# A change to a kernel

A Trainium2 kernel in raw Bass. Each change is traced through the code before it is run; then its result is given, and at the end why.

## The inputs

The reference program's inputs, by name, type and shape:

~~~text
L0_attn_x: float32 [4, 1024, 512]
L0_attn_qkv_w: float32 [1536, 512]
L0_attn_qkv_norm_w: float32 [512]
L0_attn_proj_w: float32 [512, 512]
L0_attn_proj_norm_w: float32 [512]
L0_attn_norm_w: float32 [512]
L0_attn_s: float32 [16]
L0_ffn_w_gate: float32 [2048, 512]
L0_ffn_w_up: float32 [2048, 512]
L0_ffn_w_down: float32 [512, 2048]
~~~

## The kernel

This version passes the check below. Parts that the changes do not touch are left out, as marked.

~~~python
import numpy as np
import concourse.bass as bass
from concourse import mybir
F32, F16, U32, I32 = mybir.dt.float32, mybir.dt.float16, mybir.dt.uint32, mybir.dt.int32
ALU = mybir.AluOpType
ACT = mybir.ActivationFunctionType
AX = mybir.AxisListType
P = 128
D = 512
KT = D // P
HEADS, HD = 16, 32
HPG = P // HD
GROUPS = HEADS // HPG
BATCH, SEQ = 4, 1024
TOK = BATCH * SEQ
BLK = 512
TPB = BLK // P
BPB = SEQ // BLK
NBLK = TOK // BLK
HALF = 2 * P
HID = 2048
HT = HID // P
NQ = 4
HPQ = HT // NQ
STEPS = 2 * GROUPS
SMALL = 280
LN_EPS, RMS_EPS, OUT_EPS = 1e-5, float(np.finfo(np.float32).eps), 1e-6
MAGIC = 1.5 * 2.0 ** 23
LEAST = 1e-12
X_SCALE = 2.0 ** 10
H_SCALE = 2.0 ** 9
QKV_SCALE = 2.0 ** -4
SCORE_SCALE = 2.0 ** -20
QL_SCALE = 2.0 ** -24
OUT_UNIT = 2.0 ** 32
class Count:
    def __init__(self, nc, name, per, before=0):
        self.sem, self.per, self.before = nc.alloc_semaphore(name), per, before
    def at(self, blk, k):
        if isinstance(blk, int):
            return self.before + self.per * blk + k
        return blk * self.per + (self.before + k)
# ... lines 43 to 46 left out
        after, last = s == GROUPS, s + 1 == STEPS
# ... lines 48 to 61 left out
DVE_KINDS = ("Q", "K", "V", "KT", "KV", "SC", "O", "ZT", "PJ", "D", "TX", "TH", "NA", "NR", "ST", "XN", "U", "WA", "WT", "RD",
             "HX", "FT", "QN", "SS", "SO", "HD", "WN")
def halves_late(seq):
    out, kept = [], []
    def needs(it, low):
        if it[0] == "U" or low[0] == "SL" and it[0] == "SC" or low == ("SL", *it[1:]):
            return True
        return low[0] == "UL" and it[0] == "D" and low[1] < HPQ * (it[1] + 1)
# ... lines 70 to 78 left out
TILES = [[(kind, h) for h in range(HPQ * q, HPQ * (q + 1)) for kind in ("G", "U")] for q in range(NQ)]
DOWN = [[("D", q, c) for c in range(TPB)] for q in range(NQ)]
def mix(q):
    return [x for n in range(TPB) for x in (*TILES[q][2 * n:2 * n + 2], DOWN[q - 1][n])]
def schedule():
    last = STEPS - 1
    return halves_late(attention(iter(TILES[0] + mix(1) + mix(2) + TILES[3] + DOWN[2] + DOWN[3]),
                                 lambda s: (1, 1, 1, 1, int(s < last)), 2))
def first_schedule():
    quarters = lambda kind, n: [(kind, n, i) for i in range(4)]
    hidden = lambda n: [(kind, n, i) for i in range(4) for kind in ("WH", "WC")]
    at = {
        ("G", 0): [("EL", 0), ("S4", 0), *quarters("WA", 0), ("N4", 0), ("SA", 0), ("WT", 0), ("FX", 0), ("FX", 1),
                   *quarters("WA", 1), ("FX", 2), ("FX", 3), ("EM", 0), ("MS", 0), ("WT", 1), *hidden(0), ("WL", 2),
                   *hidden(1), ("WL", 3), ("SA", 1)],
        ("U", 0): [("QN", 0)],
        ("G", 1): [("SA", 2)],
        ("U", 1): [("SA", 3), *quarters("WA", 2), ("SS", 0)],
        ("G", 2): [("WT", 2), ("SO", 0), *quarters("WA", 3)],
        ("U", 2): [*hidden(2), ("RD", 0), ("WL", 4)],
        ("G", 3): [("WT", 3), ("UM", 0), ("RD", 1)],
        ("U", 3): [*hidden(3), ("UM", 1), ("WL", 5), ("RD", 2)],
        ("G", 4): [("HX", 0), ("HX", 1), ("RD", 3)],
        ("U", 4): [("HX", 2), ("HX", 3), ("UM", 2), *quarters("WA", 4)],
        ("G", 5): [("FT", 0), ("FT", 1), ("SA", 4)],
        ("U", 5): [("FT", 2), ("FT", 3), ("UM", 3), ("TB", 0)],
        ("G", 6): [("WT", 4), *hidden(4), ("WL", 6)],
        ("U", 6): [("SO", 1), ("RD", 4), ("HD", 0), ("WN", 0)],
        ("G", 7): [*quarters("WA", 5)],
        ("U", 7): [("UM", 4)],
    }
    rest = ("-", 0)
    later = []
    for n in range(5, len(PIECES)):
        later += [*quarters("WA", n) * (n > 5), rest, rest, ("WT", n), rest, *hidden(n), ("WL", n + 2)]
    later = iter([x for x in later if x[1] < len(PIECES)])
    fill = iter(TILES[0] + TILES[1] + DOWN[0] + TILES[2] + DOWN[1] + TILES[3] + DOWN[2] + DOWN[3])
    seq = [next(fill) for _ in range(16)]
    out = [x for it in seq for x in at.pop(it, []) + [it]]
    for it in attention(fill, lambda s: (0, 1, 1, int(s == STEPS - 1), 1), 0):
        out.append(it)
        for unit in later:
            out.append(unit)
            if unit[0] not in ("WH", "WL"):
                break
    out = halves_late([it for it in out if it != rest])
    assert not at, at
    for q in range(NQ):
        for kind, it in (("gate", ("G", HPQ * q)), ("up", ("U", HPQ * q)), ("down", ("D", q, 0))):
            assert out.index(("WC", PIECES.index((kind, q)), 3)) < out.index(it), (kind, q)
    return out
PIECES = [("gate", 0), ("up", 0), ("gate", 1), ("up", 1), ("down", 0), ("gate", 2), ("up", 2), ("down", 1),
          ("gate", 3), ("up", 3), ("down", 2), ("down", 3)]
SEQUENCE = schedule()
SEQUENCE_0 = first_schedule()
POOL_TERNARY = 2
DVE_PIECES = 2
FIRST_HEADS = 3
FIRST = {"TX": "FX", "TH": "FT"}
N_SHARED = 4
def y_adds(blk):
    return [it for it in (SEQUENCE_0 if isinstance(blk, int) else SEQUENCE) if it[0] in ("D", "PJ")]
def pooled(blk):
    kinds = ("V", "Q", "K", "KT", "KV", "ZT", "PJ", "TX", "TH", "D", "FX", "FT", "WT", "SO")
    return [it for it in (SEQUENCE_0 if isinstance(blk, int) else SEQUENCE) if it[0] in kinds]
assert len(pooled(None)) % N_SHARED == 0
assert pooled(0)[-N_SHARED:] == pooled(None)[-N_SHARED:] and y_adds(0)[-N_SHARED:] == y_adds(None)[-N_SHARED:]
def build(nc, x, qkv_t, proj_t, gate_t, up_t, down_t, qn_w, on_w, pn_w, s_row, s_part, out):
    def sb(name, shape, dt):
        return nc.alloc_sbuf_tensor(name, shape, dt)
# ... lines 149 to 167 left out
    k_parts = sb("k_parts", [P, 2, HALF], F16)
    q_stack, k_stack = (sb(n, [3 * HD, HPG, HALF], F16) for n in ("q_stack", "k_stack"))
    ql = sb("ql", [P, 2, HALF], F32)
    kl = sb("kl", [P, HALF], F32)
# ... lines 172 to 186 left out
    mask = sb("mask", [P, HEADS, P], F32)
    lam_q = sb("lam_q", [P, GROUPS, P], F32)
    lam_k = sb("lam_k", [P, GROUPS, P], F32)
# ... lines 190 to 195 left out
    def table(*shape):
        start = used[0]
        used[0] += int(np.prod(shape))
        assert used[0] <= SMALL
        flat = small[:, start:used[0]]
        return flat if len(shape) == 1 else flat.rearrange("p (a b) -> p a b", a=shape[0])
# ... lines 202 to 223 left out
    banks = [nc.alloc_psum_tensor(f"bank{n}", [P, 512], F32) for n in range(8)]
    b_gate, b_up, b_sc, b_o = banks[0], banks[1], banks[2], banks[3]
    shared = banks[4:8]
    def bank_of(it, blk):
        order = pooled(blk)
        key = (FIRST[it[0]], it[1]) if ahead(blk) and it[0] in FIRST else it
        return shared[(order.index(key) - len(order)) % N_SHARED]
    def ahead(blk):
        return isinstance(blk, int) and blk < 0
    C = lambda name, per, before=0: Count(nc, name, per, before)
# ... lines 234 to 244 left out
    po = {k: C("pool_" + k, n, b) for k, n, b in (("RS", 2, 0), ("R", 2, 0))}
    ld_x = [C(f"ld_x{n}", 32) for n in range(2)]
    ld_y, st_y = C("ld_y", 16), C("st_y", 64, 16)
    stacked = {k: C("stacked_" + k, 3 * 16 * STEPS) for k in ("Q", "K")}
    def sem(name):
        return nc.alloc_semaphore(name)
    ld_qn, ld_on, ld_first = sem("ld_qn"), sem("ld_on"), [sem(f"ld_first{c}") for c in range(TPB)]
    ld_tab, ld_proj = sem("ld_tab"), sem("ld_proj")
    ld_qkv = [sem(f"ld_qkv{n}") for n in range(KT)]
    ld_piece = [sem(f"ld_piece{n}") for n in range(2)]
    s_ident, s_pool, s_arg, s_exp, s_mask, s_tab = (sem(n) for n in (
        "ident", "pool_chain", "exponents", "exp", "masked", "tables"))
    s_pro, s_sum, s_tern, s_red, s_scale, s_whi, s_ones, s_abs, s_clip = (sem(n) for n in (
        "pro_chain", "beta_sum", "ternary", "piece_max", "piece_scale", "piece_hi",
        "beta_total", "beta_part", "clipped"))
    s_inverse, s_clip_pool, s_total = sem("beta_inverse"), sem("clipped_pool"), sem("beta_read")
    s_spread, s_allmax = sem("piece_max_spread"), sem("piece_max_read")
    s_var0, s_rs0 = sem("first_variance"), sem("first_scale")
    s_wlo = {"dve": sem("piece_lo_dve"), "pool": sem("piece_lo_pool")}
    dram = {"gate": gate_t, "up": up_t, "down": down_t}
    def slot(n):
        return stage[:, n % 2, :, :]
    def piece_parts(n, i):
        kind, q = PIECES[n]
        if kind == "down":
            return [w[:, HPQ * q + i, :] for w in wd]
        h = HPQ * q + i
        return [w[:, :, P * h:P * (h + 1)] for w in (wg if kind == "gate" else wu)]
    def piece_raw(n, i):
        return slot(n)[:, i, :] if PIECES[n][0] == "down" else slot(n)[:, :, P * i:P * (i + 1)]
    def cut(n, quarters=4):
        if n < DVE_PIECES:
            return s_wlo["dve"], 4 * n + quarters
        return s_wlo["pool"], 4 * (n - DVE_PIECES) + quarters
    def raw(c):
        if c < KT:
            w = wd[1 - c // 2][:, :, :].rearrange("p i n -> p (i n)").bitcast(F32)
            return w[:, 3 * D * (c % 2):3 * D * (c % 2 + 1)], wq[:, c, :]
        return arena[:, 6144:8192], wp[:, :, :].rearrange("p k n -> p (k n)")
    def x_tile(blk, c):
        return x_late[:, c % 2, :] if ahead(blk) and c >= 2 else xin[:, c % 2, :]
    def shared_free(it, blk):
# ... lines 287 to 293 left out
        kind, k = other[0], other[1] + 1
        if kind == "WT":
            return s_allmax, k
        if kind == "SO":
            return s_total, k
        if kind in ("FX", "FT"):
            cnt = ve["TX" if kind == "FX" else "TH"]
            return cnt.sem, cnt.at(-1, k)
        if kind in ("D", "PJ"):
# ... lines 303 to 305 left out
        return cnt.sem, cnt.at(blk, k - (cnt.per if wrapped else 0))
    def tensor_item(e, it, blk):
        kind = it[0]
        if kind in ("V", "Q", "K", "KT", "KV", "ZT", "PJ", "TX", "TH", "D"):
            free = shared_free(it, blk)
            if free:
                e.wait_ge(*free)
            bank = bank_of(it, blk)
        def products(dst, lhs, rhs, start=True, stop=True):
            for n, (a, b) in enumerate(zip(lhs, rhs)):
                last = e.matmul(dst, a, b, start=start and n == 0, stop=stop and n == len(lhs) - 1)
            return last
        if kind == "V":
            c = it[1]
            if c == 0 and isinstance(blk, int):
                e.wait_ge(s_tern, KT)
            e.wait_ge(ve["TH"].sem, ve["TH"].at(blk, c + 1 - 4))
            t = slice(P * c, P * (c + 1))
            products(bank[:, :], [ht[n][:, k, t] for k in range(KT) for n in range(2)],
                     [wq[:, k, 2 * D:3 * D] for k in range(KT) for n in range(2)]).then_inc(pe["V"].sem, 1)
        elif kind in ("Q", "K"):
            s = it[1]
            a, j = divmod(s, GROUPS)
            if (kind, s) == ("Q", 0) and isinstance(blk, int):
                e.wait_ge(s_tern, KT)
            e.wait_ge(ve["TH"].sem, ve["TH"].at(blk, 2 * a + 2 - 4))
            f = (D if kind == "K" else 0) + P * j
            products(bank[:, 0:HALF], [wq[:, k, f:f + P] for k in range(KT) for n in range(2)],
                     [ht[n][:, k, HALF * a:HALF * (a + 1)] for k in range(KT) for n in range(2)])\
                .then_inc(pe[kind].sem, 1)
        elif kind == "KT":
            s = it[1]
            e.wait_ge(ve["K"].sem, ve["K"].at(blk, s + 1))
            for c in range(2):
                last = e.transpose(bank[:, P * c:P * (c + 1)], kl[:, P * c:P * (c + 1)], ident[:, :])
            last.then_inc(pe["KT"].sem, 1)
        elif kind == "SC":
            _, s, c = it
            e.wait_ge(ve["K"].sem, ve["K"].at(blk, s + 1))
            e.wait_ge(stacked["Q"].sem, stacked["Q"].at(blk, 48 * (s + 1)))
# ... lines 346 to 354 left out
            e.wait_ge(ve["KT"].sem, ve["KT"].at(blk, s + 1))
# ... lines 356 to 361 left out
        elif kind == "O":
# ... lines 363 to 372 left out
            for h in range(HPG):
                f = slice(P * j + HD * h, P * j + HD * (h + 1))
                last = products(b_o[:, P * c + HD * h:P * c + HD * (h + 1)],
                                [smp[0][:, h, :], smp[0][:, h, :], smp[1][:, h, :]],
                                [v[n][:, c, f] for n in (0, 1, 0)], start=False, stop=h == HPG - 1)
            last.then_inc(pe["O"].sem, 1)
        elif kind == "ZT":
            c = it[1]
            e.wait_ge(ve["ZN"].sem, ve["ZN"].at(blk, c + 1))
            for k in range(KT):
                last = e.transpose(bank[:, P * k:P * (k + 1)], o[:, c % 2, P * k:P * (k + 1)], ident[:, :])
            last.then_inc(pe["ZT"].sem, 1)
        elif kind == "PJ":
            c = it[1]
            if c == 0 and isinstance(blk, int):
                e.wait_ge(s_tern, KT + 1)
            e.wait_ge(ve["Z"].sem, ve["Z"].at(blk, c + 1))
            products(bank[:, :], [z[n][:, k, :] for k in range(KT) for n in range(2)],
                     [wp[:, k, :] for k in range(KT) for n in range(2)]).then_inc(pe["PJ"].sem, 1)
        elif kind in ("TX", "TH"):
            c = it[1]
            made = ve["XN" if kind == "TX" else "H"]
            e.wait_ge(made.sem, made.at(blk, c + 1))
            for k in range(KT):
                last = e.transpose(bank[:, P * k:P * (k + 1)], x_tile(blk, c)[:, P * k:P * (k + 1)], ident[:, :])
            last.then_inc(pe[kind].sem, 1)
        elif kind in ("G", "U"):
            h = it[1]
            if (kind, h) == ("G", 0):
                e.wait_ge(ve["TX"].sem, ve["TX"].at(blk, 0))
            if isinstance(blk, int):
                e.wait_ge(*cut(PIECES.index(("gate" if kind == "G" else "up", h // HPQ)), h % HPQ + 1))
            t = slice(P * h, P * (h + 1))
            w, bank, free = (wg, b_gate, ac["SILU"]) if kind == "G" else (wu, b_up, ve["GT"])
# ... lines 407 to 409 left out
        elif kind == "D":
            _, q, c = it
            e.wait_ge(ve["GL"].sem, ve["GL"].at(blk, HPQ * (q + 1)))
            if c == 0 and isinstance(blk, int):
                e.wait_ge(*cut(PIECES.index(("down", q))))
            g, t = gated[q % 2], slice(P * c, P * (c + 1))
            products(bank[:, :], [g[n][:, i, t] for i in range(HPQ) for n in (0, 0, 1)],
                     [wd[n][:, HPQ * q + i, :] for i in range(HPQ) for n in (0, 1, 0)]).then_inc(pe["D"].sem, 1)
    def scalar_item(e, it, blk):
        kind = it[0]
        if kind == "V":
            e.wait_ge(pe["V"].sem, pe["V"].at(blk, it[1] + 1))
            e.activation(v[0][:, it[1] % 2, :], bank_of(it, blk)[:, :], ACT.Copy, scale=QKV_SCALE).then_inc(ac["V"].sem, 1)
        elif kind in ("Q", "K"):
            parts = q_parts if kind == "Q" else k_parts
            e.wait_ge(pe[kind].sem, pe[kind].at(blk, it[1] + 1))
            if it[1] or not isinstance(blk, int):
                e.wait_ge(stacked[kind].sem, stacked[kind].at(blk, 48 * it[1]))
            e.activation(parts[:, 0, :], bank_of(it, blk)[:, 0:HALF], ACT.Copy, scale=QKV_SCALE).then_inc(ac[kind].sem, 1)
        elif kind == "KT":
            e.wait_ge(pe["KT"].sem, pe["KT"].at(blk, it[1] + 1))
            e.activation(kt[0], bank_of(it, blk)[:, 0:HALF], ACT.Copy).then_inc(ac["KT"].sem, 1)
        elif kind == "SC":
            _, s, c = it
            e.wait_ge(ve["SM"].sem, ve["SM"].at(blk, 2 * s + c + 1))
            e.activation(smp[0][:, :, :], sm[:, :, :], ACT.Copy).then_inc(ac["SM"].sem, 1)
        elif kind == "NA":
            c = it[1]
# ... lines 438 to 441 left out
        elif kind == "ZT":
            c = it[1]
            e.wait_ge(pe["ZT"].sem, pe["ZT"].at(blk, c + 1))
            e.activation(z[0][:, :, :], bank_of(it, blk)[:, :].rearrange("p (k t) -> p k t", k=KT), ACT.Copy)\
                .then_inc(ac["Z"].sem, 1)
        elif kind in ("TX", "TH"):
            c = it[1]
            dst, scale = (xt, X_SCALE) if kind == "TX" else (ht, 1.0)
            e.wait_ge(pe[kind].sem, pe[kind].at(blk, c + 1))
            e.activation(dst[0][:, :, P * c:P * (c + 1)], bank_of(it, blk)[:, :].rearrange("p (k t) -> p k t", k=KT),
                         ACT.Copy, scale=scale).then_inc(ac[kind].sem, 1)
        elif kind == "G":
            h = it[1]
            q = h // HPQ
            e.wait_ge(pe["G"].sem, pe["G"].at(blk, h + 1))
            e.wait_ge(ve["GL"].sem, ve["GL"].at(blk, h))
            e.activation(sg[:, :], b_gate[:, :], ACT.Silu, scale=sgate[:, q:q + 1]).then_inc(ac["SILU"].sem, 1)
        elif kind == "U":
            h = it[1]
            q = h // HPQ
            e.wait_ge(ve["GT"].sem, ve["GT"].at(blk, h + 1))
            e.activation(gated[q % 2][0][:, h % HPQ, :], sg[:, :], ACT.Copy).then_inc(ac["GH"].sem, 1)
    chain = [0]
    def vector_item(e, it, blk):
        kind = it[0]
        def lo(dst, src, scale, hi, ready, k):
            e.wait_ge(ready.sem, ready.at(blk, k))
            if scale == 1.0:
                return e.tensor_tensor(dst, src, hi, ALU.subtract)
            return e.scalar_tensor_tensor(out=dst, in0=src, scalar=scale, in1=hi, op0=ALU.mult, op1=ALU.subtract)
        def link(ins):
            chain[0] += 1
            ins.then_inc(ve["CHAIN"].sem, 1)
            e.wait_ge(ve["CHAIN"].sem, ve["CHAIN"].at(blk, chain[0]))
        if kind == "V":
            c = it[1] % 2
            lo(v[1][:, c, :], bank_of(it, blk)[:, :], QKV_SCALE, v[0][:, c, :], ac["V"], it[1] + 1).then_inc(ve["V"].sem, 1)
        elif kind == "Q":
            s = it[1]
            b = bank_of(it, blk)
            lo(q_parts[:, 1, :], b[:, 0:HALF], QKV_SCALE, q_parts[:, 0, :], ac["Q"], s + 1)\
                .then_inc(ve["QL"].sem, 1)
            e.tensor_tensor(ql[:, s % 2, :].rearrange("p (c t) -> p c t", c=2),
                            b[:, 0:HALF].rearrange("p (c t) -> p c t", c=2),
                            lam_q[:, s % GROUPS, :].unsqueeze(1).to_broadcast([P, 2, P]), ALU.mult)\
                .then_inc(ve["Q"].sem, 1)
        elif kind == "K":
            s = it[1]
            b = bank_of(it, blk)
            lo(k_parts[:, 1, :], b[:, 0:HALF], QKV_SCALE, k_parts[:, 0, :], ac["K"], s + 1)\
                .then_inc(ve["KL"].sem, 1)
            e.tensor_tensor(kl[:, :].rearrange("p (c t) -> p c t", c=2),
                            b[:, 0:HALF].rearrange("p (c t) -> p c t", c=2),
                            lam_k[:, s % GROUPS, :].unsqueeze(1).to_broadcast([P, 2, P]), ALU.mult)\
                .then_inc(ve["K"].sem, 1)
        elif kind == "KT":
            s = it[1]
            lo(kt[1], bank_of(it, blk)[:, 0:HALF], 1.0, kt[0], ac["KT"], s + 1).then_inc(ve["KT"].sem, 1)
        elif kind == "SC":
# ... lines 501 to 503 left out
            e.tensor_tensor(sm[:, :, :], b_sc[:, :].rearrange("p (h t) -> p h t", h=HPG),
                            mask[:, HPG * j:HPG * (j + 1), :], ALU.mult).then_inc(ve["SM"].sem, 1)
        elif kind == "SL":
            _, s, c = it
# ... lines 508 to 515 left out
                                   op0=ALU.mult, op1=ALU.mult).then_inc(ve["KVM"].sem, 1)
            e.wait_ge(ve["KVM"].sem, ve["KVM"].at(blk, s + 1))
            e.scalar_tensor_tensor(out=state1[:, :], in0=state[:, a, j, :], scalar=part[:, 4, j:j + 1],
                                   in1=kvm[:, 0, :], op0=ALU.mult, op1=ALU.add).then_inc(ve["S1"].sem, 1)
            e.wait_ge(ve["S1"].sem, ve["S1"].at(blk, s + 1))
            e.scalar_tensor_tensor(out=state[:, 1 - a, j, :], in0=state1[:, :], scalar=part[:, 4, j:j + 1],
                                   in1=kvm[:, 1, :], op0=ALU.mult, op1=ALU.add).then_inc(ve["S2"].sem, 1)
        elif kind == "O":
            _, s, c = it
            if c == 0:
                return
            a, j = divmod(s, GROUPS)
            e.wait_ge(pe["O"].sem, pe["O"].at(blk, 2 * s + 2))
            e.wait_ge(pe["ZT"].sem, pe["ZT"].at(blk, 2 * a))
            if s == 0 and isinstance(blk, int):
                e.wait_ge(s_tern, KT + 1)
            e.tensor_tensor(o[:, :, P * j:P * (j + 1)].rearrange("p c (h d) -> p c h d", h=HPG),
                            b_o[:, 0:HALF].rearrange("p (c h d) -> p c h d", c=2, h=HPG),
                            head[:, 3, HPG * j:HPG * (j + 1)].unsqueeze(1).unsqueeze(3).to_broadcast([P, 2, HPG, HD]),
                            ALU.mult).then_inc(ve["OUT"].sem, 1)
        elif kind == "NA":
            c = it[1]
            e.wait_ge(ac["SQ"].sem, ac["SQ"].at(blk, c + 1))
            e.tensor_tensor_reduce(out=osq[:, :], in0=osq[:, :], in1=on2_b[:, :], scale=1.0, scalar=0.0,
                                   op0=ALU.mult, op1=ALU.add, accum_out=nrm[:, 1, c % 2:c % 2 + 1])\
                .then_inc(ve["SUM"].sem, 1)
        elif kind == "NR":
            a = it[1]
            e.wait_ge(ve["SUM"].sem, ve["SUM"].at(blk, 2 * a + 2))
            link(e.tensor_scalar(nrm[:, 2, :], nrm[:, 0, :], RMS_EPS / D, RMS_EPS * OUT_EPS, ALU.mult, ALU.add))
            e.scalar_tensor_tensor(out=nrm[:, 3, :], in0=nrm[:, 1, :], scalar=1.0 / D, in1=nrm[:, 2, :],
                                   op0=ALU.mult, op1=ALU.add).then_inc(ve["U"].sem, 1)
# ... lines 548 to 555 left out
        elif kind in ("PJ", "D"):
# ... lines 557 to 579 left out
        elif kind == "XN":
            p = it[1]
            e.wait_ge(po["RS"].sem, po["RS"].at(blk, p + 1))
            for c in range(2):
                t = x_tile(blk, 2 * p + c)
                e.tensor_scalar(t, t, mv[:, c, 0:1], rs[:, 0, c:c + 1],
                                ALU.subtract, ALU.mult).then_inc(ve["XN"].sem, 1)
        elif kind == "TX":
            c = it[1]
# ... lines 589 to 602 left out
            e.wait_ge(pe["U"].sem, pe["U"].at(blk, h + 1))
# ... lines 604 to 611 left out
    def pool_item(e, it, blk):
        if it[0] == "ST":
            e.wait_ge(ve["VAR"].sem, ve["VAR"].at(blk, it[1] + 1))
            e.tensor_tensor(rs[:, :, :], var_ab[:, 0:2, :], mhalf[:, :].rearrange("p (a b) -> p a b", a=2), ALU.pow)\
                .then_inc(po["RS"].sem, 1)
        elif it[0] == "NR":
            e.wait_ge(ve["U"].sem, ve["U"].at(blk, it[1] + 1))
            e.tensor_tensor(nrm[:, 4, :], nrm[:, 3, :], mhalf[:, 0:2], ALU.pow).then_inc(po["R"].sem, 1)
    def rows(start, n):
        return slice(start, start + n) if isinstance(start, int) else bass.ds(start, n)
    def stack_item(e, it, blk):
        kind, s = it
        parts, stack, hi_at, lo_at = ((q_parts, q_stack, (0, 2), 1) if kind == "Q" else (k_parts, k_stack, (0, 1), 2))
        e.wait_ge(ac[kind].sem, ac[kind].at(blk, s + 1))
        for g in hi_at:
            e.dma_start(stack[HD * g:HD * (g + 1), :, :], parts[:, 0, :]).then_inc(stacked[kind].sem, 16)
        e.wait_ge(ve[kind + "L"].sem, ve[kind + "L"].at(blk, s + 1))
        e.dma_start(stack[HD * lo_at:HD * (lo_at + 1), :, :], parts[:, 1, :]).then_inc(stacked[kind].sem, 16)
    def load_x(e, blk, row, c):
        if ahead(blk):
            e.dma_start(x_tile(blk, c), x[rows(row + P * c, P), :]).then_inc(ld_first[c], 16)
            return
        e.wait_ge(pe["TH"].sem, pe["TH"].at(blk, c - 1))
        e.dma_start(xin[:, c % 2, :], x[rows(row + P * c, P), :]).then_inc(ld_x[c % 2].sem, 16)
    def blocks(e, body):
        body(0)
        with e.Fori(1, NBLK) as blk:
            body(blk)
    with nc.Block() as block:
        @block.sync
        def _(e):
# ... lines 643 to 645 left out
            def load_piece(n):
                kind, q = PIECES[n]
                if n >= 2:
                    e.wait_ge(*cut(n - 2))
                e.dma_start(slot(n), dram[kind][q, :, :, :]).then_inc(ld_piece[n % 2], 16)
            load_piece(0)
            for c in range(KT):
                e.dma_start(raw(c)[0], qkv_t[:, 1536 * c:1536 * (c + 1)]).then_inc(ld_qkv[c], 16)
                if c == 0:
                    load_piece(1)
            e.dma_start(qn_b[:, :], qn_w.partition_broadcast(P)).then_inc(ld_qn, 16)
            e.dma_start(raw(KT)[0], proj_t).then_inc(ld_proj, 16)
            e.dma_start(on2_b[:, :], on_w.partition_broadcast(P)).then_inc(ld_on, 16)
            e.dma_start(op_b[:, :], pn_w.partition_broadcast(P)).then_inc(ld_on, 16)
            def body(blk):
                row = (blk + 1) % NBLK * BLK
                adds = y_adds(blk)
                for it in SEQUENCE_0 if isinstance(blk, int) else SEQUENCE:
# ... lines 664 to 674 left out
                    elif it in adds and all(i[-1] != it[-1] for i in adds[adds.index(it) + 1:]):
                        c = it[-1]
                        e.wait_ge(ve["Y"].sem, ve["Y"].at(blk, adds.index(it) + 1))
                        e.dma_start(out[rows(blk * BLK + P * c, P), :], y[:, c, :]).then_inc(st_y.sem, 16)
                    elif kind == "WL":
                        load_piece(n)
            blocks(e, body)
            e.wait_ge(st_y.sem, st_y.at(NBLK, 0))
        @block.gpsimd
        def _(e):
            done = [0]
            def link(ins):
                done[0] += 1
                ins.then_inc(s_pool, 1)
                e.wait_ge(s_pool, done[0])
# ... lines 690 to 696 left out
            link(e.iota(sm[:, 1, :].bitcast(I32), [[1, P]], base=0, channel_multiplier=0))
            link(e.tensor_scalar(ramp_diff, sm[:, 0, :].bitcast(I32), 0.0, None, ALU.max))
            e.tensor_scalar(ramp_back, sm[:, 1, :].bitcast(I32), -1.0, float(P), ALU.mult, ALU.add)
            e.tensor_copy(ramp, sm[:, 1, :].bitcast(I32))
            e.wait_ge(ld_tab, 32)
            e.tensor_scalar(head[:, 0, :], sr[:, :], -1.0, None, ALU.mult)
            e.tensor_scalar(part[:, 0, :], sp[:, :], -1.0, None, ALU.mult)
            e.tensor_scalar(head[:, 1, :], sr[:, :], 0.0, float(P - 1), ALU.min, ALU.mult)
            e.tensor_scalar(part[:, 1, :], sp[:, :], 0.0, float(P - 1), ALU.min, ALU.mult)
            e.tensor_scalar(part[:, 2, :], sp[:, :], 0.0, float(P), ALU.min, ALU.mult).then_inc(s_arg, 1)
            e.wait_ge(s_arg, 1)
            def mask_exponent(h):
                return e.tensor_scalar(mask[:, h, :], ramp_diff, head[:, 0, h:h + 1], head[:, 1, h:h + 1],
                                       ALU.mult, ALU.add)
            for h in range(FIRST_HEADS):
                mask_exponent(h)
            def first_item(it):
                kind, n = it[:2]
                if kind == "S4":
                    e.wait_ge(s_var0, 1)
                    e.tensor_tensor(rs_0, var_0[:, 0:2, :], mhalf_0.rearrange("p (a c) -> p a c", a=2), ALU.pow)\
                        .then_inc(s_rs0, 1)
                    for h in range(FIRST_HEADS, HEADS):
                        last = mask_exponent(h)
                    last.then_inc(s_arg, 1)
                    e.memset(state[:, 0, :, :], 0.0)
                    for m in range(NBLK):
                        bound = 0.0 if m % BPB == 0 else float(np.finfo(np.float32).max)
                        e.memset(keep[:, 0, m:m + 1], -bound)
                        e.memset(keep[:, 1, m:m + 1], bound)
                elif kind == "RD" and n >= POOL_TERNARY:
                    w = raw(n)[0]
                    e.wait_ge(s_inverse, 1 if n < KT else 2)
                    link(e.tensor_scalar(w, w, beta[:, 4:5] if n < KT else beta[:, 5:6], MAGIC, ALU.mult, ALU.add))
                    e.tensor_scalar(w, w, MAGIC + 1.0, MAGIC - 1.0, ALU.min, ALU.max).then_inc(s_clip_pool, 1)
                elif kind == "MS":
                    e.wait_ge(s_exp, 2)
                    e.affine_select(out=mask[:, :, :], in_=mask[:, :, :], compare_op=ALU.is_ge, fill=0.0, base=0,
                                    pattern=[[0, HEADS], [1, P]], channel_multiplier=-1).then_inc(s_mask, 1)
                elif kind == "WC" and n >= DVE_PIECES:
                    i = it[2]
                    e.wait_ge(s_whi, 4 * n + i + 1)
                    hi_part, lo_part = piece_parts(n, i)
                    e.tensor_tensor(lo_part, piece_raw(n, i), hi_part, ALU.subtract).then_inc(cut(n)[0], 1)
            def body(blk):
                for it in SEQUENCE_0 if isinstance(blk, int) else SEQUENCE:
                    first_item(it)
                    pool_item(e, it, blk)
            blocks(e, body)
        @block.scalar
        def _(e):
            e.sem_inc(ac["SILU"].sem, ac["SILU"].before)
            for dst, src in ((sr[:, :], s_row.partition_broadcast(P)), (sp[:, :], s_part)):
                e.dma_start(dst, src).then_inc(ld_tab, 16)
            def first_item(it):
                kind, n = it[:2]
                if kind == "FX":
                    scalar_item(e, ("TX", n), -1)
                elif kind == "FT":
                    scalar_item(e, ("TH", n), -1)
                elif kind == "SA":
                    src, dst = raw(n)
                    e.wait_ge(ld_qkv[n] if n < KT else ld_proj, 16)
                    e.activation(dst, src, ACT.Abs, accum_out=beta[:, 12 + n:13 + n] if n < KT else beta[:, 1:2])\
                        .then_inc(s_abs, 1)
                elif kind == "UM":
                    src, dst = raw(n)
                    e.wait_ge(*((s_clip, n + 1) if n < POOL_TERNARY else (s_clip_pool, n + 1 - POOL_TERNARY)))
                    e.activation(dst, src, ACT.Copy, bias=-MAGIC).then_inc(s_tern, 1)
                elif kind == "EL":
                    e.wait_ge(s_arg, 1)
                    for j in range(GROUPS):
                        e.activation(lam_q[:, j, :], ramp, ACT.Exp, scale=part[:, 0, j:j + 1], bias=part[:, 1, j:j + 1])
                        e.activation(lam_k[:, j, :], ramp_back, ACT.Exp, scale=part[:, 0, j:j + 1],
                                     bias=part[:, 2, j:j + 1])
                    e.activation(head[:, 2, :], head[:, 1, :], ACT.Exp, scale=-1.0)
                    e.activation(part[:, 4, :], part[:, 0, :], ACT.Exp, scale=float(P))
                    e.activation(part[:, 5, :], part[:, 2, :], ACT.Exp, scale=-1.0).then_inc(s_exp, 1)
                elif kind == "EM":
                    e.wait_ge(s_arg, 2)
                    e.activation(mask[:, :, :], mask[:, :, :], ACT.Exp).then_inc(s_exp, 1)
                elif kind == "TB":
                    e.wait_ge(s_exp, 2)
                    e.activation(lam_q[:, :, :], lam_q[:, :, :], ACT.Copy, scale=QL_SCALE)
                    e.activation(lam_k[:, :, :], lam_k[:, :, :], ACT.Copy, scale=QKV_SCALE).then_inc(s_tab, 1)
                    e.wait_ge(s_mask, 1)
                    e.activation(mask[:, :, :], mask[:, :, :], ACT.Copy, scale=SCORE_SCALE).then_inc(s_tab, 1)
                elif kind == "WH":
                    i = it[2]
                    e.wait_ge(s_scale, n + 1)
                    last = e.activation(piece_parts(n, i)[0], piece_raw(n, i), ACT.Copy, scale=ws[:, n:n + 1])
                    if n >= DVE_PIECES:
                        last = e.activation(piece_raw(n, i), piece_raw(n, i), ACT.Copy, scale=ws[:, n:n + 1])
                    last.then_inc(s_whi, 1)
            def body(blk):
                for it in SEQUENCE_0 if isinstance(blk, int) else SEQUENCE:
                    first_item(it)
                    scalar_item(e, it, blk)
            blocks(e, body)
        @block.tensor
        def _(e):
            e.sem_inc(pe["ZT"].sem, pe["ZT"].before)
            e.wait_ge(s_ident, 2)
            def first_item(it):
                kind, n = it
                if kind == "FX":
                    tensor_item(e, ("TX", n), -1)
                elif kind == "FT":
                    tensor_item(e, ("TH", n), -1)
                elif kind in ("WT", "SO"):
                    free = shared_free(it, 0)
                    if free:
                        e.wait_ge(*free)
                    bank = bank_of(it, 0)
                    if kind == "WT":
                        e.wait_ge(s_red, n + 1)
                        e.transpose(bank[:, 0:P], pm[:, n:n + 1].to_broadcast([P, P]), ident[:, :]).then_inc(s_spread, 1)
# ... lines 814 to 817 left out
            def body(blk):
                for it in SEQUENCE_0 if isinstance(blk, int) else SEQUENCE:
                    if it[0] in ("FX", "FT", "WT", "SO"):
                        first_item(it)
                    else:
                        tensor_item(e, it, blk)
            blocks(e, body)
        @block.vector
        def _(e):
            done = [0]
            def link(ins):
                done[0] += 1
                ins.then_inc(s_pro, 1)
                e.wait_ge(s_pro, done[0])
# ... lines 832 to 834 left out
            e.tensor_copy(diag[:, :].rearrange("p (h d) -> p h d", h=HPG),
                          pm4[:, :].unsqueeze(2).to_broadcast([P, HPG, HD]))
            for name in ("Q", "K", "KT", "KVM", "SM", "OUT", "SUM", "Z", "Y", "GT", "GL"):
                e.sem_inc(ve[name].sem, ve[name].before)
            def power(a, b):
                link(e.tensor_scalar(am[:, a:b], am[:, a:b], LEAST, None, ALU.max))
                link(e.tensor_scalar(p2[:, a:b].bitcast(U32), am[:, a:b].bitcast(U32), 0x7F800000, None, ALU.bitwise_and))
                link(e.reciprocal(ip[:, a:b], p2[:, a:b]))
            def first_item(it):
# ... lines 844 to 856 left out
                elif kind == "N4":
                    e.wait_ge(s_rs0, 1)
                    for c in range(TPB):
                        t = x_tile(-1, c)
                        e.tensor_scalar(t, t, mv_0[:, c, 0:1], rs_0[:, 0, c:c + 1],
                                        ALU.subtract, ALU.mult).then_inc(ve["XN"].sem, 1)
                elif kind == "FX":
                    vector_item(e, ("TX", n), -1)
                elif kind == "FT":
                    vector_item(e, ("TH", n), -1)
                elif kind == "QN":
                    e.wait_ge(ld_qn, 16)
                    link(e.tensor_reduce(am[:, 12:13], qn_b[:, :], axis=AX.X, op=ALU.max, apply_absolute_value=True))
                    power(12, 13)
                    link(e.tensor_scalar(qn_b[:, :], qn_b[:, :], ip[:, 12:13], H_SCALE, ALU.mult, ALU.mult))
                elif kind == "HX":
                    e.wait_ge(pe["TX"].sem, pe["TX"].at(-1, n + 1))
                    t = x_tile(-1, n)
                    e.scalar_tensor_tensor(out=t, in0=t, scalar=rs_0[:, 1, n:n + 1], in1=qn_b[:, :],
                                           op0=ALU.mult, op1=ALU.mult).then_inc(ve["H"].sem, 1)
                elif kind == "SS":
                    e.wait_ge(s_abs, KT)
                    e.tensor_reduce(beta[:, 0:1], beta[:, 12:16], axis=AX.X, op=ALU.add).then_inc(s_sum, 1)
                elif kind == "SO":
                    e.wait_ge(s_ones, n + 1)
                    e.tensor_scalar(beta[:, 2 + n:3 + n], bank_of(it, 0)[:, 0:1], 1.0 / ((3 - 2 * n) * D * D), 1e-5,
                                    ALU.mult, ALU.max).then_inc(s_total, 1)
                    e.wait_ge(s_total, n + 1)
                    e.reciprocal(beta[:, 4 + n:5 + n], beta[:, 2 + n:3 + n]).then_inc(s_inverse, 1)
                elif kind == "RD" and n < POOL_TERNARY:
                    w = raw(n)[0]
                    e.wait_ge(s_inverse, 1)
                    link(e.tensor_scalar(w, w, beta[:, 4:5], MAGIC, ALU.mult, ALU.add))
                    e.tensor_scalar(w, w, MAGIC + 1.0, MAGIC - 1.0, ALU.min, ALU.max).then_inc(s_clip, 1)
                elif kind == "HD":
                    link(e.tensor_scalar(beta[:, 6:7], beta[:, 2:3], p2[:, 12:13], 1.0 / H_SCALE, ALU.mult, ALU.mult))
                    link(e.tensor_scalar(beta[:, 7:8], beta[:, 6:7], beta[:, 6:7], OUT_UNIT * HD ** -0.5,
                                         ALU.mult, ALU.mult))
                    e.wait_ge(s_exp, 2)
                    link(e.tensor_scalar(head[:, 3, :], head[:, 2, :], beta[:, 6:7], beta[:, 7:8], ALU.mult, ALU.mult))
                    e.wait_ge(s_tab, 2)
                elif kind == "WN":
                    e.wait_ge(ld_on, 32)
                    link(e.tensor_reduce(am[:, 13:14], op_b[:, :], axis=AX.X, op=ALU.max, apply_absolute_value=True))
                    power(13, 14)
                    link(e.tensor_tensor(op_b[:, :], op_b[:, :], on2_b[:, :], ALU.mult))
                    e.tensor_scalar(op_b[:, :], op_b[:, :], ip[:, 13:14], H_SCALE, ALU.mult, ALU.mult)
                    e.tensor_tensor(on2_b[:, :], on2_b[:, :], on2_b[:, :], ALU.mult)
                    link(e.tensor_scalar(beta[:, 8:9], beta[:, 3:4], p2[:, 13:14], 1.0 / H_SCALE, ALU.mult, ALU.mult))
                elif kind == "WA":
                    i = it[2]
                    e.wait_ge(ld_piece[n % 2], 16 * (n // 2 + 1))
                    if n and i == 0:
                        e.wait_ge(s_red, n)
                    last = e.tensor_reduce(pm4[:, i:i + 1], slot(n)[:, i, :], axis=AX.X, op=ALU.max,
                                           apply_absolute_value=True)
                    if i == 3:
                        link(last)
                        e.tensor_reduce(pm[:, n:n + 1], pm4[:, :], axis=AX.X, op=ALU.max).then_inc(s_red, 1)
                elif kind == "WT":
                    what, q = PIECES[n]
                    e.wait_ge(s_spread, n + 1)
                    e.tensor_reduce(am[:, n:n + 1], bank_of(it, 0)[:, 0:P], axis=AX.X, op=ALU.max).then_inc(s_allmax, 1)
                    e.wait_ge(s_allmax, n + 1)
                    power(n, n + 1)
                    if what == "gate":
                        e.tensor_scalar(sgate[:, q:q + 1], p2[:, n:n + 1], 2.0 ** -24, None, ALU.mult)
                        e.tensor_scalar(cu[:, q:q + 1], ip[:, n:n + 1], 2.0 ** -29, None, ALU.mult)
                    if what == "down":
                        g, u = PIECES.index(("gate", q)), PIECES.index(("up", q))
                        link(e.tensor_scalar(cd[:, q:q + 1], p2[:, g:g + 1], p2[:, u:u + 1], None, ALU.mult))
                        e.tensor_scalar(cd[:, q:q + 1], cd[:, q:q + 1], p2[:, n:n + 1], 2.0 ** -9, ALU.mult, ALU.mult)
                    e.tensor_scalar(ws[:, n:n + 1], ip[:, n:n + 1], 2.0 ** 14, None, ALU.mult).then_inc(s_scale, 1)
                elif kind == "WC" and n < DVE_PIECES:
# ... lines 931 to 933 left out
                    e.scalar_tensor_tensor(out=lo_part, in0=piece_raw(n, i), scalar=ws[:, n:n + 1], in1=hi_part,
                                           op0=ALU.mult, op1=ALU.subtract).then_inc(cut(n)[0], 1)
            def body(blk):
                chain[0] = 0
                if not isinstance(blk, int):
                    e.wait_ge(ve["S2"].sem, ve["S2"].at(blk, 0))
                    e.tensor_scalar(state[:, 0, :, :].rearrange("p j n -> p (j n)"),
                                    state[:, 0, :, :].rearrange("p j n -> p (j n)"),
                                    keep[:, 0, bass.ds(blk, 1)], keep[:, 1, bass.ds(blk, 1)], ALU.max, ALU.min)\
                        .then_inc(ve["KEEP"].sem, 1)
                    e.wait_ge(ve["KEEP"].sem, ve["KEEP"].at(blk, 0))
# ... lines 945 to 949 left out
def kernel(L0_attn_x, L0_attn_qkv_w, L0_attn_qkv_norm_w, L0_attn_proj_w, L0_attn_proj_norm_w,
# ... lines 951 to 953 left out
    def a(t):
        return np.asarray(t)
    by_dim = a(L0_attn_qkv_w).reshape(3, GROUPS, HPG, HD, D)
    qkv = np.concatenate([by_dim[:2].transpose(0, 1, 3, 2, 4).reshape(2 * D, D), by_dim[2].reshape(D, D)])
    hidden = lambda w: a(w).T.reshape(KT, P, NQ, HID // NQ).transpose(2, 1, 0, 3)
    arrays = {
# ... lines 960 to 967 left out
        "s_part": np.tile(a(L0_attn_s).reshape(GROUPS, HPG).T, (HD, 1)),
# ... lines 969 to 971 left out
    aps = [nc.dram_tensor(n, t.shape, mybir.dt.from_np(t.dtype), kind="ExternalInput").ap() for n, t in arrays.items()]
    out = nc.dram_tensor("out", (TOK, D), F32, kind="ExternalOutput").ap()
# ... lines 974 to 977 left out
~~~

## The check

Each version is built for the chip and then run in the instruction-level simulator with its race detector on. The run must end, and the outputs must be finite and agree with the reference within bounds. A version can fail by a data race, a semaphore race, a deadlock, NaN or inf, wrong values, a read of memory that it has not written, or a refusal by the build. The simulator fills memory that was never written with NaN and refuses most reads of bytes that still belong to an earlier tile.

## Change 1, to the kernel above

~~~diff
--- before.py
+++ after.py
@@ -99,13 +99,13 @@
         ("G", 3): [("WT", 3), ("UM", 0), ("RD", 1)],
         ("U", 3): [*hidden(3), ("UM", 1), ("WL", 5), ("RD", 2)],
         ("G", 4): [("HX", 0), ("HX", 1), ("RD", 3)],
-        ("U", 4): [("HX", 2), ("HX", 3), ("UM", 2), *quarters("WA", 4)],
+        ("U", 4): [("HX", 2), ("HX", 3), *quarters("WA", 4)],
         ("G", 5): [("FT", 0), ("FT", 1), ("SA", 4)],
-        ("U", 5): [("FT", 2), ("FT", 3), ("UM", 3), ("TB", 0)],
-        ("G", 6): [("WT", 4), *hidden(4), ("WL", 6)],
-        ("U", 6): [("SO", 1), ("RD", 4), ("HD", 0), ("WN", 0)],
-        ("G", 7): [*quarters("WA", 5)],
-        ("U", 7): [("UM", 4)],
+        ("U", 5): [("FT", 2), ("FT", 3)],
+        ("G", 6): [("WT", 4), *hidden(4)[:2], ("SO", 1)],
+        ("U", 6): [*hidden(4)[2:4], ("RD", 4), ("HD", 0), ("WN", 0)],
+        ("G", 7): [*hidden(4)[4:6], *quarters("WA", 5)],
+        ("U", 7): [*hidden(4)[6:], ("WL", 6)],
     }
     rest = ("-", 0)
     later = []
@@ -257,7 +257,7 @@
     s_pro, s_sum, s_tern, s_red, s_scale, s_whi, s_ones, s_abs, s_clip = (sem(n) for n in (
         "pro_chain", "beta_sum", "ternary", "piece_max", "piece_scale", "piece_hi",
         "beta_total", "beta_part", "clipped"))
-    s_inverse, s_clip_pool, s_total = sem("beta_inverse"), sem("clipped_pool"), sem("beta_read")
+    s_inverse, s_tern_pool, s_total = sem("beta_inverse"), sem("ternary_pool"), sem("beta_read")
     s_spread, s_allmax = sem("piece_max_spread"), sem("piece_max_read")
     s_var0, s_rs0 = sem("first_variance"), sem("first_scale")
     s_wlo = {"dve": sem("piece_lo_dve"), "pool": sem("piece_lo_pool")}
@@ -318,7 +318,8 @@
         if kind == "V":
             c = it[1]
             if c == 0 and isinstance(blk, int):
-                e.wait_ge(s_tern, KT)
+                e.wait_ge(s_tern, POOL_TERNARY)
+                e.wait_ge(s_tern_pool, KT - POOL_TERNARY)
             e.wait_ge(ve["TH"].sem, ve["TH"].at(blk, c + 1 - 4))
             t = slice(P * c, P * (c + 1))
             products(bank[:, :], [ht[n][:, k, t] for k in range(KT) for n in range(2)],
@@ -327,7 +328,8 @@
             s = it[1]
             a, j = divmod(s, GROUPS)
             if (kind, s) == ("Q", 0) and isinstance(blk, int):
-                e.wait_ge(s_tern, KT)
+                e.wait_ge(s_tern, POOL_TERNARY)
+                e.wait_ge(s_tern_pool, KT - POOL_TERNARY)
             e.wait_ge(ve["TH"].sem, ve["TH"].at(blk, 2 * a + 2 - 4))
             f = (D if kind == "K" else 0) + P * j
             products(bank[:, 0:HALF], [wq[:, k, f:f + P] for k in range(KT) for n in range(2)],
@@ -385,7 +387,7 @@
         elif kind == "PJ":
             c = it[1]
             if c == 0 and isinstance(blk, int):
-                e.wait_ge(s_tern, KT + 1)
+                e.wait_ge(s_tern_pool, KT + 1 - POOL_TERNARY)
             e.wait_ge(ve["Z"].sem, ve["Z"].at(blk, c + 1))
             products(bank[:, :], [z[n][:, k, :] for k in range(KT) for n in range(2)],
                      [wp[:, k, :] for k in range(KT) for n in range(2)]).then_inc(pe["PJ"].sem, 1)
@@ -528,7 +530,7 @@
             e.wait_ge(pe["O"].sem, pe["O"].at(blk, 2 * s + 2))
             e.wait_ge(pe["ZT"].sem, pe["ZT"].at(blk, 2 * a))
             if s == 0 and isinstance(blk, int):
-                e.wait_ge(s_tern, KT + 1)
+                e.wait_ge(s_tern_pool, KT + 1 - POOL_TERNARY)
             e.tensor_tensor(o[:, :, P * j:P * (j + 1)].rearrange("p c (h d) -> p c h d", h=HPG),
                             b_o[:, 0:HALF].rearrange("p (c h d) -> p c h d", c=2, h=HPG),
                             head[:, 3, HPG * j:HPG * (j + 1)].unsqueeze(1).unsqueeze(3).to_broadcast([P, 2, HPG, HD]),
@@ -728,11 +730,16 @@
                     w = raw(n)[0]
                     e.wait_ge(s_inverse, 1 if n < KT else 2)
                     link(e.tensor_scalar(w, w, beta[:, 4:5] if n < KT else beta[:, 5:6], MAGIC, ALU.mult, ALU.add))
-                    e.tensor_scalar(w, w, MAGIC + 1.0, MAGIC - 1.0, ALU.min, ALU.max).then_inc(s_clip_pool, 1)
+                    link(e.tensor_scalar(w, w, MAGIC + 1.0, MAGIC - 1.0, ALU.min, ALU.max))
+                    e.tensor_scalar(raw(n)[1], w, MAGIC, 1.0, ALU.subtract, ALU.mult).then_inc(s_tern_pool, 1)
                 elif kind == "MS":
                     e.wait_ge(s_exp, 2)
                     e.affine_select(out=mask[:, :, :], in_=mask[:, :, :], compare_op=ALU.is_ge, fill=0.0, base=0,
                                     pattern=[[0, HEADS], [1, P]], channel_multiplier=-1).then_inc(s_mask, 1)
+                    e.tensor_scalar(lam_q[:, :, :], lam_q[:, :, :], QL_SCALE, 1.0, ALU.mult, ALU.mult)
+                    e.tensor_scalar(lam_k[:, :, :], lam_k[:, :, :], QKV_SCALE, 1.0, ALU.mult, ALU.mult)
+                    e.wait_ge(s_mask, 1)
+                    e.tensor_scalar(mask[:, :, :], mask[:, :, :], SCORE_SCALE, 1.0, ALU.mult, ALU.mult).then_inc(s_tab, 1)
                 elif kind == "WC" and n >= DVE_PIECES:
                     i = it[2]
                     e.wait_ge(s_whi, 4 * n + i + 1)
@@ -761,7 +768,7 @@
                         .then_inc(s_abs, 1)
                 elif kind == "UM":
                     src, dst = raw(n)
-                    e.wait_ge(*((s_clip, n + 1) if n < POOL_TERNARY else (s_clip_pool, n + 1 - POOL_TERNARY)))
+                    e.wait_ge(s_clip, n + 1)
                     e.activation(dst, src, ACT.Copy, bias=-MAGIC).then_inc(s_tern, 1)
                 elif kind == "EL":
                     e.wait_ge(s_arg, 1)
@@ -775,15 +782,11 @@
                 elif kind == "EM":
                     e.wait_ge(s_arg, 2)
                     e.activation(mask[:, :, :], mask[:, :, :], ACT.Exp).then_inc(s_exp, 1)
-                elif kind == "TB":
-                    e.wait_ge(s_exp, 2)
-                    e.activation(lam_q[:, :, :], lam_q[:, :, :], ACT.Copy, scale=QL_SCALE)
-                    e.activation(lam_k[:, :, :], lam_k[:, :, :], ACT.Copy, scale=QKV_SCALE).then_inc(s_tab, 1)
-                    e.wait_ge(s_mask, 1)
-                    e.activation(mask[:, :, :], mask[:, :, :], ACT.Copy, scale=SCORE_SCALE).then_inc(s_tab, 1)
                 elif kind == "WH":
                     i = it[2]
                     e.wait_ge(s_scale, n + 1)
+                    if PIECES[n] == ("down", 0):
+                        e.wait_ge(s_tern_pool, KT - POOL_TERNARY)
                     last = e.activation(piece_parts(n, i)[0], piece_raw(n, i), ACT.Copy, scale=ws[:, n:n + 1])
                     if n >= DVE_PIECES:
                         last = e.activation(piece_raw(n, i), piece_raw(n, i), ACT.Copy, scale=ws[:, n:n + 1])
@@ -894,7 +897,7 @@
                                          ALU.mult, ALU.mult))
                     e.wait_ge(s_exp, 2)
                     link(e.tensor_scalar(head[:, 3, :], head[:, 2, :], beta[:, 6:7], beta[:, 7:8], ALU.mult, ALU.mult))
-                    e.wait_ge(s_tab, 2)
+                    e.wait_ge(s_tab, 1)
                 elif kind == "WN":
                     e.wait_ge(ld_on, 32)
                     link(e.tensor_reduce(am[:, 13:14], op_b[:, :], axis=AX.X, op=ALU.max, apply_absolute_value=True))
~~~

### Trace

1. Hunks in order.
- `first_schedule`: removes `("UM", 2)`, `("UM", 3)`, `("UM", 4)` and `("TB", 0)`. It spreads `hidden(4)` over G6, U6, G7 and U7, moves `("SO", 1)` to G6, and moves `("WL", 6)` to U7.
- Semaphores: `s_clip_pool` becomes `s_tern_pool`.
- Tensor V and Q: wait `s_tern` 2 and `s_tern_pool` 2. PJ and vector O: wait `s_tern_pool` 3.
- Pool RD: clip is linked, then a third op writes `raw(n)[1]` (`wq` or `wp`).
- Pool MS: scales `lam_q`, `lam_k` and `mask`, and increments `s_tab`.
- Scalar: UM waits `s_clip` only; TB is gone; WH of `("down", 0)` waits `s_tern_pool` 2.
- Vector HD: waits `s_tab` 1.

2. Does the schedule still satisfy its assertions? `hidden(4)` is WH0, WC0, WH1, WC1, WH2, WC2, WH3, WC3. The slices `[:2]`, `[2:4]`, `[4:6]`, `[6:]` cover it once each, in order. `("WC", 4, 3)` lands before U7, while `("D", 0, 0)` comes after the first 16 fill items. `assert not at` holds, since every key is one of G0 to U7. The body of `halves_late` is partly left out, but the order of G, U and D is untouched.

3. Are the shared banks rotated differently? The pooled kinds include WT, SO, FX and FT but neither UM, TB, WH nor WC. Before: FT0, FT1, FT2, FT3, WT4, SO1. After: the same, because WT4 precedes SO1 inside G6. Every `bank_of` index is unchanged, and so is the tail compared by the `N_SHARED` assert.

4. Ternary counts. Vector handles RD 0 and 1, each incrementing `s_clip`; scalar UM 0 waits 1 and UM 1 waits 2, raising `s_tern` to 2. Pool handles RD 2, 3 and 4, raising `s_tern_pool` to 1, 2 and 3. V and Q ask for 2 and 4-2=2, covering `wq` rows 0 to 3. PJ asks for 5-2=3, which is `wp`. K has no wait of its own, but it issues after Q 0 on the same tensor queue, whose sequencer has passed those waits. No printed line still waits for `s_tern` above 2 or `s_tab` above 1.

5. Can Pool's new write to `wq` or `wp` meet scalar's Abs output to the same bytes? SA 0 to 3 increment `s_abs`; vector SS has `e.wait_ge(s_abs, KT)`, then `s_sum`, SO 0 and `s_inverse` 1. RD 2 and 3 wait for that. For n=4 the route is SA 4, tensor SO 1, vector SO 1, `s_inverse` 2. The tensor lines of SO are left out, yet the passing code already needed that order, because Pool overwrote `raw(4)[0]`, which SA 4 reads, behind the same wait.

6. Is the Pool chain itself sound? The first op is linked, the second is now linked too, and the third reads `w` after `e.wait_ge(s_pool, done[0])`. Values: w lies in MAGIC-1 to MAGIC+1 after clipping; subtracting MAGIC gives -1, 0 or 1, exact in F16. Shapes are 1536 against `wq[:, c, :]`, and 2048 against the flattened `wp`. All are SBUF operands, so Pool may reach them.

7. The staging overlap. `wd[0]` and `wd[1]` hold raw(2), raw(3) and raw(0), raw(1) in their first 3072 fp32 words. Down piece 0 fills tiles 0 to 3, fp32 words 0 to 1023. WH writes `wd[0]`, the bytes of raw(2), formerly read by UM 2 on scalar itself and now by Pool. The question is whether WH can overtake Pool. `if PIECES[n] == ("down", 0): e.wait_ge(s_tern_pool, KT - POOL_TERNARY)` covers both RD 2 and RD 3. Down 1 (n=7) touches words 1024 to 2047 of raw(2) and raw(3), later on the same scalar queue, so it is behind that wait too.

8. Pool's low half goes to `wd[1]` words 0 to 1023, raw(0), which scalar UM 0 reads. WC(4,0) waits `s_whi` 17, posted by WH(4,0), behind UM 0 (G3) and UM 1 (U3) on scalar. ScalarE is a strict FIFO by the Trainium skill's PSUM page, so the increment on completion covers the earlier reads.

9. Slot reuse. `load_piece(6)` waits `cut(4)` = `s_wlo["pool"]` 4*2+4=12. Pieces 2, 3 and 4 give exactly 12 after WC(4,3). WL 6 now stands after that item. WA 5 reads slot 1 with `ld_piece[1]` at 48, from loads 1, 3 and 5; WL 5 is still in U3. WL 7 comes from `later`, after WL 6.

10. The tables. EL's last op and EM give `s_exp` 2; Pool MS waits 2, so `lam_q`, `lam_k` and `mask` are written by scalar beforehand. The two lam ops do not read what affine_select writes. The mask scaling waits `s_mask` 1. Does `s_tab` 1 cover the lam ops, which increment nothing? Each Q7 core starts N+1 only after its share of N, and an instruction completes only when all eight have finished, as the skill's GPSIMD page has it. So completion of the mask op implies theirs. Vector HD waits `s_tab` 1 before any Q, K or SC item reads them, and no scalar copy of these remains, so nothing is scaled twice.

11. A wait lost with TB: scalar no longer waits `s_mask`. Which scalar writes leaned on it? Pool's reads of the ramps end before `s_arg` 2, which scalar still takes in EM. Vector writes to `sm` remain behind HD, whose `s_tab` follows all of Pool's mask work.

12. Deadlock. Scalar WH(4,0) in G6 needs RD 2 and 3 on Pool. Pool reaches them after WC(3,3), needing `s_whi` 16 from scalar in U3, and `s_inverse` 1 from vector in G2. Both are earlier. Pool RD 4 (U6) needs vector SO 1 (G6), which needs tensor SO 1 and SA 4 (G5). WC(4,1) before it needs scalar WH(4,1), preceded by the G6 item. Vector HD needs only MS of G0. Every edge named here points backward in the sequence.

13. The arena. raw(4) is `arena[:, 6144:8192]`, last read by UM 4 on scalar before, and now by Pool. Vector's first write to `o` waits `s_tern_pool` 3, the visible guard. NA's scalar item follows OUT, and ZT and `z` follow `o`. What else lives in that arena range is in left-out allocation lines. If `v` or another scalar-written tile did, the waits that covered UM 4 on scalar might not cover Pool's read. Nothing printed puts one there.

14. `wp` consumers: the only printed reader is PJ, guarded once in block 0. `s_tern_pool` has Pool alone as its incrementer and is never cleared, so no other increment can meet its waits. Scalar WH values of piece 4 are unaffected by the split.

15. Weighing. No printed line yields a fault. The riskiest new access is scalar WH of down 0 overwriting raw(2) while Pool may still read it; the added wait for `s_tern_pool` 2 closes it. The residual risk is the hidden arena layout and any hidden wait on `s_tern` or `s_tab`. The forecast is a pass.

Verdict before the run: it passes the check (chance of passing: 80 in 100).

### Result

The version passed the check.

## Why change 1 passed

A near version failed with a data race:

~~~text
RaceCondition: Single-core race (core 0)
WRITE(wd_hi) without proper synchronization with prior op READ(wd_hi) which is Pool instruction #68, but this WRITE is only synchronized with Pool instructions through #63.
Prior Instruction I-470 :  PL TensorScalarPtr wait:S[pool_chain]>=4 out=[dt.float16@wq_set+3072:[[6144, 128], [1, 1536]]] in=[dt.float32@wd_hi_set:[[4096, 128], [1, 1536]], 12582912, 1] op0=AluOpType.subtract reverse0=False op1=AluOpType.mult reverse1=False apply_transpose=False is_tensor_scalar_addr=False is_scalar_tensor_tensor=False is_tensor_tensor_scan=False negate_second_output=False  update:S[ternary_pool]++1
[cut]
~~~

From that version to this one:

~~~diff
--- before.py
+++ after.py
@@ -103,8 +103,8 @@
         ("G", 5): [("FT", 0), ("FT", 1), ("SA", 4)],
         ("U", 5): [("FT", 2), ("FT", 3)],
-        ("G", 6): [("WT", 4), *hidden(4), ("WL", 6)],
-        ("U", 6): [("SO", 1), ("RD", 4), ("HD", 0), ("WN", 0)],
-        ("G", 7): [*quarters("WA", 5)],
-        ("U", 7): [],
+        ("G", 6): [("WT", 4), *hidden(4)[:2], ("SO", 1)],
+        ("U", 6): [*hidden(4)[2:4], ("RD", 4), ("HD", 0), ("WN", 0)],
+        ("G", 7): [*hidden(4)[4:6], *quarters("WA", 5)],
+        ("U", 7): [*hidden(4)[6:], ("WL", 6)],
     }
     rest = ("-", 0)
@@ -786,4 +786,6 @@
                     i = it[2]
                     e.wait_ge(s_scale, n + 1)
+                    if PIECES[n] == ("down", 0):
+                        e.wait_ge(s_tern_pool, KT - POOL_TERNARY)
                     last = e.activation(piece_parts(n, i)[0], piece_raw(n, i), ACT.Copy, scale=ws[:, n:n + 1])
                     if n >= DVE_PIECES:
~~~

The place that could most easily break is `wd_hi`, which is reused. By `raw(c)`, rows 2 and 3 of the fp32 qkv weights lie in `wd[0]` until they become `wq`. `("WH", 4, i)`, piece `("down", 0)`, writes fp16 down weights over words 0 to 1023 of that same buffer.

Before the change, UM 2 and UM 3 read those rows on ScalarE, and the same queue later ran WH. The change gives that read to Pool: `e.tensor_scalar(raw(n)[1], w, MAGIC, 1.0, ALU.subtract, ALU.mult).then_inc(s_tern_pool, 1)`. The waits that WH already had do not cover that read on Pool.

The near version's message shows Pool #68, I-470, reading 1536 words from the start of `wd_hi_set` into `wq_set+3072`, which is RD 2. The later WRITE was ordered with Pool only through #63. The message does not name that write; it is likely WH of piece 4.

The line that differs and closes this is `e.wait_ge(s_tern_pool, KT - POOL_TERNARY)`, value 2, reached after both RD 2 and RD 3. The other differing hunk only places `hidden(4)`, `("SO", 1)` and `("WL", 6)` elsewhere and adds no wait. The rule, that a write must be ordered behind another engine's read, comes from the message.

On a chip. No chip run of this version is shown, and a pass in the simulator leaves that open.

The trace in hindsight. Step 7 decided it: it found that WH on ScalarE overwrites `raw(2)` while Pool may still read it, and closed this with the wait for 2. Recounting gives words 0 to 1023 for down 0, and 1536 words each for `raw(2)` and `raw(3)`.

Step 12 holds in "Vector HD needs only MS of G0", though it does not name HD's own `e.wait_ge(s_exp, 2)`: MS on Pool takes the same wait before it raises `s_tab`, so that wait adds no new need.

Step 4 assumed K follows Q 0, though `attention` is partly left out. Steps 5, 11 and 13 leaned on left-out SO lines, on unseen uses of `sm` and on the arena layout. The pass settles for the simulator the doubts about the arena and about hidden waits on `s_tern` or `s_tab`.

To carry over. When a read of a reused buffer moves to another engine, list each later write to those bytes, and find a semaphore wait that covers the last moved read.
